# A change to a kernel

A Trainium2 kernel in raw Bass. Each change is traced through the code before it is run; then its result is given, and at the end why.

## The inputs

From the reference program:

~~~python
kernel_name = 'mk_adj_seq_d1_adj_512_18ca49'
_drawn_inputs = setup_inputs
def setup_inputs(seed: int = 0):
    np.random.seed(seed)
    _w = jnp.asarray
    def _rec_inputs():
        import jax
        import jax.numpy as jnp
        _gk = jax.random.key(seed)
        x = -0.0005207 + 1.001 * jax.random.normal(jax.random.fold_in(_gk, 1), (8192, 512), jnp.float32)
        _a = jax.random.bernoulli(jax.random.fold_in(_gk, 2), 0.00195312, (8192, 8192))
        adj = _a.astype(jnp.int32)
        return x, adj
    x, adj = _rec_inputs()
    def _L0_gnn_setup():
        import jax, jax.numpy as jnp
        import numpy as np
        N, DIM = (4096, 512)
        F_OUT = DIM // 8
        HID = int(DIM * 2.0)
        ALPHA = 0.2
        MASK_VAL = -9000000000000000.0
        def _layernorm(x, g, b, eps=1e-05):
            mu = x.mean(-1, keepdims=True)
            var = ((x - mu) ** 2).mean(-1, keepdims=True)
            return (x - mu) * jax.lax.rsqrt(var + eps) * g + b
        key = jax.random.key(seed)
        ks = jax.random.split(key, 8)
        x = jax.random.normal(ks[0], (N, DIM), jnp.float32)
        adj = jax.random.randint(ks[1], (N, N), 0, 2, jnp.int32)
        W = jax.random.normal(ks[2], (DIM, F_OUT), jnp.float32) * 0.1
        a = jax.random.normal(ks[3], (2 * F_OUT, 1), jnp.float32) * 0.1
        fc_w = jax.random.normal(ks[4], (DIM, F_OUT), jnp.float32) * 0.1
        fc_b = jnp.zeros((DIM,), jnp.float32)
        ln1_g = jnp.ones((DIM,), jnp.float32)
        ln1_b = jnp.zeros((DIM,), jnp.float32)
        ln2_g = jnp.ones((DIM,), jnp.float32)
        ln2_b = jnp.zeros((DIM,), jnp.float32)
        fc1_w = jax.random.normal(ks[5], (HID, DIM), jnp.float32) * 0.05
        fc1_b = jnp.zeros((HID,), jnp.float32)
        fc2_w = jax.random.normal(ks[6], (DIM, HID), jnp.float32) * 0.05
        fc2_b = jnp.zeros((DIM,), jnp.float32)
        return dict(x=x, adj=adj, W=W, a=a, fc_w=fc_w, fc_b=fc_b, ln1_g=ln1_g, ln1_b=ln1_b, ln2_g=ln2_g, ln2_b=ln2_b, fc1_w=fc1_w, fc1_b=fc1_b, fc2_w=fc2_w, fc2_b=fc2_b)
    _L0_gnn_all = _L0_gnn_setup()
    _L0_gnn_in = {k: v for k, v in _L0_gnn_all.items() if k in ('W', 'a', 'fc_w', 'fc_b', 'ln1_g', 'ln1_b', 'ln2_g', 'ln2_b', 'fc1_w', 'fc1_b', 'fc2_w', 'fc2_b', )}
    del _L0_gnn_all
    return {
        "x": x,
        "adj": adj,
        "L0_gnn_W": _L0_gnn_in["W"],
        "L0_gnn_a": _L0_gnn_in["a"],
        "L0_gnn_fc_w": _L0_gnn_in["fc_w"],
        "L0_gnn_fc_b": _L0_gnn_in["fc_b"],
        "L0_gnn_ln1_g": _L0_gnn_in["ln1_g"],
        "L0_gnn_ln1_b": _L0_gnn_in["ln1_b"],
        "L0_gnn_ln2_g": _L0_gnn_in["ln2_g"],
        "L0_gnn_ln2_b": _L0_gnn_in["ln2_b"],
        "L0_gnn_fc1_w": _L0_gnn_in["fc1_w"],
        "L0_gnn_fc1_b": _L0_gnn_in["fc1_b"],
        "L0_gnn_fc2_w": _L0_gnn_in["fc2_w"],
        "L0_gnn_fc2_b": _L0_gnn_in["fc2_b"],
    }
def setup_inputs(seed=0):
    import zlib
    import numpy as np
    out = dict(_drawn_inputs(seed))
    spreads = {'L0_gnn_fc_b': (0.0, 0.1),
     'L0_gnn_ln1_g': (1.0, 0.2),
     'L0_gnn_ln1_b': (0.0, 0.1),
     'L0_gnn_ln2_g': (1.0, 0.2),
     'L0_gnn_ln2_b': (0.0, 0.1),
     'L0_gnn_fc1_b': (0.0, 0.1),
     'L0_gnn_fc2_b': (0.0, 0.1)}
    factors = {}
    for name, (base, spread) in spreads.items():
        noise = np.random.default_rng([zlib.crc32(name.encode()), seed]).standard_normal(out[name].shape)
        drawn = base * np.exp(spread * noise) if base else spread * noise
        out[name] = jnp.asarray(drawn.astype(out[name].dtype))
    for name, factor in factors.items():
        out[name] = (out[name] * factor).astype(out[name].dtype)
    return out
~~~

## The kernel

This version passes the check below. Parts that the changes do not touch are left out, as marked.

~~~python
from contextlib import ExitStack
import concourse.bass as bass
from concourse import mybir
F32 = mybir.dt.float32
F32R = mybir.dt.float32r
BF16 = mybir.dt.bfloat16
I32 = mybir.dt.int32
I8 = mybir.dt.int8
U8 = mybir.dt.uint8
U32 = mybir.dt.uint32
FP8 = mybir.dt.float8e4
ALU = mybir.AluOpType
ACT = mybir.ActivationFunctionType
AX_X = mybir.AxisListType.X
RMAX = bass.bass_isa.ReduceOp.max
P = 128
Q = 32
SLOPE = 0.2
EPS = 1e-5
HEADROOM = 48.0
EDGE_BYTE = 0x40
EDGE_WORD = 0x40404040
class Steps:
    def __init__(self, eng, sem, before):
        self.eng, self.sem, self.n = eng, sem, before
    def did(self, ins):
        ins.then_inc(self.sem, 1)
        self.n = self.n + 1
    def wait(self):
        self.eng.wait_ge(self.sem, self.n)
def gat_layer(nc, x, adj, W, a, fc_wT, fc_b, ln1_g, ln1_b, ln2_g, ln2_b, fc1_wT, fc1_b, fc2_wT, fc2_b, out):
    N, D = x.shape
    F = W.shape[1]
    HID = fc1_wT.shape[1]
    KC = D // P
    HC = HID // P
    C1 = F + 1
    PART = 3 * C1
    NB = N // 512
    SUB = 4
    NBL = 16
    STG = 4
# ... lines 43 to 54 stand in the diff
    with ExitStack() as ctx:
        def sb(name, shape, dt):
# ... lines 57 to 65 stand in the diff
        fcl = sb("fcl", [P, D], F32R)
        adj_ring = sb("adj_ring", [P, RING, 2048], I32)
        byte_ring = sb("byte_ring", [P, BYTES, 2048], U8)
        edges = sb("edges", [P, 2, 2048], U32)
        signs = sb("signs", [P, CR, 512], U32)
# ... lines 71 to 78 stand in the diff
        srows = sb("srows", [P, 2, 512], F32)
        hcat = sb("hcat", [P, SUB, P], F32R)
        hT = sb("hT", [P, SUB * P], F32R)
        biases = sb("biases", [P, 2, D], F32)
        ident = sb("ident", [P, P], F32)
# ... lines 84 to 87 left out
        nd_tab = sb("nd_tab", [P, NT], F32)
        u_tab = sb("u_tab", [P, NT, 2], F32)
        ab_tab = sb("ab_tab", [P, NT, 2], F32)
# ... lines 91 to 95 left out
        rstd = sb("rstd", [P, 2, 4], F32)
        mv2 = sb("mv2", [P, 2, 2], F32)
        rstd2 = sb("rstd2", [P, 2], F32)
        mhalf = sb("mhalf", [P, 4], F32)
        eps = sb("eps", [P, 4], F32)
        dmax = sb("dmax", [P, 4], F32)
        den = sb("den", [P, 3, SUB], F32)
        acc = ctx.enter_context(nc.psum_tensor("acc", [P, SUB, 512], F32))
# ... lines 104 to 115 stand in the diff
        a_bc = srows[:, 1, 0:2 * F]
        crow = srows[:, 1, 128:194]
# ... lines 118 to 125 stand in the diff
        hp = work[:, 1804:2060].rearrange("p (s c) -> p s c", s=SUB)
        uf = [work[:, v * 1040:(v + 1) * 1040].rearrange("p (t c) -> p t c", t=16) for v in range(2)]
        eb = edges[:, :, :].bitcast(FP8).rearrange("p g (b i k) -> p g b i k", b=4, k=4)
        sbm = signs[:, :, :].bitcast(FP8).rearrange("p c (i k) -> p c i k", k=4)
        sbi = signs[:, :, :].bitcast(I8).rearrange("p c (i k) -> p c i k", k=4)
# ... lines 131 to 144 left out
        x_turned = sem("x_turned")
        xT_ready = sem("xT_ready")
        wh_done = sem("wh_done")
        wh_ready = sem("wh_ready")
        table_step = sem("table_step")
        s_stored = sem("s_stored")
        s_landed = sem("s_landed")
        dmax_ready = sem("dmax_ready")
        s_turned = sem("s_turned")
        wsum_done = sem("wsum_done")
        exps_done = sem("exps_done")
        uv_rest = sem("uv_rest")
        uv_part = sem("uv_part")
        srow_landed = sem("srow_landed")
# ... lines 159 to 164 stand in the diff
        act_signs = sem("act_signs")
        dve_signs = sem("dve_signs")
        mask_step = sem("mask_step")
        masks_used = sem("masks_used")
# ... lines 169 to 190 left out
        w_low = sem("w_low")
        c1_done = sem("c1_done")
        c1_ready = sem("c1_ready")
        CONSTS = 16 * 6
        block = ctx.enter_context(nc.Block())
        @block.sync
        def _(sp):
            def load_xin(b, u):
                for q in (0, 1):
# ... lines 200 to 205 stand in the diff
                sp.dma_start(lnc[:, i, :], v).then_inc(const_landed, 16)
            for u in range(1, 4):
                load_xin(u, u)
            sp.dma_start(b1c[:], fc1_b).then_inc(late_landed, 16)
            for i, v in enumerate((fc_b, fc2_b)):
# ... lines 211 to 248 stand in the diff
                  .then_inc(x_landed, 16)
            def store(m, p):
                sp.dma_start(out[bass.ds(m * 512 + p * 256, 256), :].rearrange("(t p) d -> p t d", p=P),
                             xrows[:, 2 * p:2 * p + 2, :]).then_inc(stored[p], 16)
            def ahead(n, j, last=False):
                if not (last and j >= 8):
                    due = 16 * n + (j + 9 - RING)
                    sp.wait_ge(bytes_ready, due)
                    load_piece(n + (j + 8) // 16, (j + 8) % 16)
                if j == 4 and not last:
# ... lines 259 to 272 stand in the diff
                    ahead(n, j, last)
                    if j == 2 and not first:
                        due = 2 * n - 3
                        sp.wait_ge(out_added, due)
                        store(n - 2, 0)
                    if j == 6:
                        due = 4 * n - 2
                        sp.wait_ge(x1_done, due)
                        load_x(n - 1, 1)
                    if j == 10 and not first:
                        due = 2 * n - 2
                        sp.wait_ge(out_added, due)
                        store(n - 2, 1)
                    if j == 13:
                        due = 4 * n
                        sp.wait_ge(x1_done, due)
# ... lines 289 to 293 left out
            sp.wait_ge(out_added, 2 * NB - 3)
            store(NB - 2, 0)
            sp.wait_ge(x1_done, 4 * NB - 2)
            load_x(NB - 1, 1)
            for p in range(2):
                if p:
                    sp.wait_ge(out_added, 2 * NB - 1)
                    store(NB - 1, 0)
                sp.wait_ge(out_added, 2 * NB - 2 + 2 * p)
                store(NB - 2 + p, 1)
            for p in range(2):
                sp.wait_ge(stored[p], 16 * NB)
        @block.gpsimd
        def _(pool):
# ... lines 308 to 313 left out
            def inverse_of(b, s, used):
                pool.wait_ge(stats_done, b + 1)
                if used:
                    pool.wait_ge(wh_ready, b - 1)
                pool.tensor_tensor(rstd[:, s, :], mv[:, s, :, 1], eps[:], ALU.add).then_inc(var_step, 1)
                pool.wait_ge(var_step, b + 1)
                pool.tensor_tensor(rstd[:, s, :], rstd[:, s, :], mhalf[:], ALU.pow).then_inc(rstd_ready, 1)
            for b in range(2):
                inverse_of(b, b, False)
# ... lines 323 to 329 stand in the diff
                    h = 2 * p + t
                    pool.wait_ge(aggr_done, 4 * m + (h + 1))
                    pool.tensor_tensor(rstd2[:, t:t + 1], mv2[:, t, 1:2], eps[:, 0:1], ALU.add).then_inc(var2_step, 1)
                    pool.wait_ge(var2_step, 4 * m + (h + 1))
                    pool.tensor_tensor(rstd2[:, t:t + 1], rstd2[:, t:t + 1], mhalf[:, 0:1], ALU.pow)\
# ... lines 335 to 339 left out
        def _(act):
            def load_xin(b, u, quarters=(2, 3)):
                for q in quarters:
# ... lines 343 to 379 stand in the diff
                for t in range(2):
                    for v in range(2):
                        act.wait_ge(uv_rest, 6 * st + 2 * t + v + 1)
                        c = PART * v + C1 * t
                        act.activation(uv[:, 16 * st:16 * st + 16, c:c + C1], uf[v], ACT.Copy).then_inc(uv_part, 1)
            def load_next(n, i, last=False):
                if not (last and i + RING >= 16):
                    done = 16 * n + (i + 1)
                    act.wait_ge(bytes_ready, done)
# ... lines 389 to 397 stand in the diff
                if b == 0:
                    act.wait_ge(srow_landed, 16 * n + 16)
                if not (16 * n + b < CR):
                    act.wait_ge(masks_used, 16 * n + (b + 1 - CR))
                for k in act_chunks(n, b):
                    last = act.activation(sbi[:, b % CR, :, k], srows[:, n % 2, :], ACT.Sign,
# ... lines 404 to 429 stand in the diff
                    act.activation(w1h[:, j // 2, 512 * (j % 2):512 * (j % 2) + 512], xrows[:, j % 4, :], ACT.Copy,
                                   scale=lnc[:, 2, j // 2:j // 2 + 1]).then_inc(w_high, 1)
                else:
                    act.activation(w2h[:, j - 8, :], xrows[:, j % 4, :], ACT.Copy).then_inc(w_high, 1)
# ... lines 434 to 456 left out
                    move_h2(m, 1, j - 14)
            def slot(n, j, halves=2, last=False):
                if j >= 1:
# ... lines 460 to 480 stand in the diff
            for j in range(16):
                slot(NB - 1, j, last=True)
            m = NB - 1
# ... lines 484 to 496 left out
        def _(pe):
            def turn_x(b, u, k):
# ... lines 499 to 501 left out
                mm.then_inc(x_turned, 1)
# ... lines 503 to 519 left out
            def piece(b, u, landed):
                pe.wait_ge(xin_landed[u], landed)
                for k in range(4):
                    if k == 3:
                        pe.wait_ge(stats_step, b + 1)
                    turn_x(b, u, k)
                    if k:
                        project_x(b, u, k - 1)
                    else:
                        project_x(b - 1, u - 1, 3)
                    if k == 0:
                        pe.wait_ge(wh_ready, b - 1)
# ... lines 532 to 544 left out
            for i in range(1, 4):
                for u in range(4):
                    piece(4 * i + u, u, 64 * i + 64)
            project_x(NBL - 1, 3, 3)
            pe.wait_ge(wh_ready, NBL)
            for g in range(8):
# ... lines 551 to 558 stand in the diff
                    pe.wait_ge(uv_rest, 6 * (b // 4) + 6)
                for s in range(SUB):
                    if b == 0 and not (n == 0):
# ... lines 562 to 576 left out
            def fc(m, p, t, to=turn[:, 1, :]):
# ... lines 578 to 583 left out
                rows = hT[:, P * (2 * p + t):P * (2 * p + t) + P]
                pe.matmul(to, rows, fch[:], start=True, stop=False)
                pe.matmul(to, rows, fcl[:], start=False, stop=True).then_inc(fc_done, 1)
# ... lines 587 to 628 left out
            def slot(n, j, halves=2):
# ... lines 630 to 645 left out
            def fc1_bias(j):
                pe.wait_ge(w_landed[j % 4], 16 * (j // 4 + 1))
                for i in range(4):
                    h = 4 * (j % 2) + i
                    mm = pe.matmul(rowp[:, 0, h:h + 1], xrows[:, j % 4, P * i:P * i + P], lnc[:, 3, j // 2:j // 2 + 1],
# ... lines 651 to 662 stand in the diff
                    slot(n, j)
            m = NB - 1
            for j in range(8):
# ... lines 666 to 694 left out
        def _(dve):
            def stats(b, i, u):
                dve.wait_ge(xin_landed[u], 64 * i + 64)
                for k in range(4):
                    last = dve.bn_stats(stat[:, k, :], xin[u][:, D * k:D * k + D])
                last.then_inc(stats_step, 1)
                dve.wait_ge(stats_step, b + 1)
                if not (b < 2):
                    dve.wait_ge(rstd_ready, b - 1)
                for k in range(4):
                    last = dve.bn_aggr(mv[:, u % 2, k, :], stat[:, k, :])
                last.then_inc(stats_done, 1)
                dve.wait_ge(stats_done, b + 1)
# ... lines 708 to 712 left out
            for i in range(2):
                prep.did(dve.tensor_tensor(wprod, wraw, a_bc[:, F * i:F * i + F].unsqueeze(1).to_broadcast([P, KC, F]),
                                           ALU.mult))
                prep.wait()
                prep.did(dve.tensor_reduce(wx[:, :, F + i:F + i + 1], wprod, AX_X, ALU.add))
                prep.wait()
            for c in range(KC):
                last = dve.tensor_scalar(b1rep[:, c, :], ones[:], lnc[:, 1, c:c + 1], None, ALU.mult)
# ... lines 721 to 726 left out
            prep.wait()
            prep.did(dve.scalar_tensor_tensor(wx, rowp[:, 1, 0:66].unsqueeze(1).to_broadcast([P, KC, F + 2]), -1.0 / D, wx,
                                              ALU.mult, ALU.add))
            def keep_wh(b, u):
                dve.wait_ge(rstd_ready, b + 1)
                dve.wait_ge(wh_done, b + 1)
                got = rowp[:, u % 2, 0:264].rearrange("p (k f) -> p k f", k=4)
                dve.tensor_tensor(wh_scaled[:, u % 2], got, rstd[:, u % 2, :].unsqueeze(2).to_broadcast([P, 4, F + 2]), ALU.mult)\
                   .then_inc(wh_step, 1)
                dve.wait_ge(wh_step, b + 1)
                dve.tensor_tensor(whs[:, bass.ds(4 * b, 4), :], wh_scaled[:, u % 2, :, 0:F],
                                  crow[:, 0:F].unsqueeze(1).to_broadcast([P, 4, F]), ALU.add)
                dve.tensor_tensor(sd_tab[:, :, bass.ds(4 * b, 4)].rearrange("p v t -> p t v"), wh_scaled[:, u % 2, :, F:F + 2],
# ... lines 740 to 785 stand in the diff
                tab.wait()
                tab.did(dve.scalar_tensor_tensor(lt_tab, t_tab, SLOPE, t_tab, ALU.mult, ALU.max))
                tab.wait()
                tab.did(dve.tensor_tensor(ab_tab[:, :, 0], t_tab, lt_tab, ALU.subtract))
                tab.did(dve.scalar_tensor_tensor(ab_tab[:, :, 1], t_tab, SLOPE, lt_tab, ALU.mult, ALU.subtract))
                tab.did(dve.tensor_reduce(wsum[:], turn[:, 1, :].rearrange("p (t f) -> p f t", f=F), AX_X, ALU.add))
            def turn_piece(n, i):
                st = i // SUB
                dve.wait_ge(bytes_ready, 16 * n + (i + 1))
                if i % SUB == 0 and not (16 * n + 4 * st < 8):
                    dve.wait_ge(masks_used, 16 * n + (4 * st - 4))
                g = 4 * (i % SUB)
                dst = edges[:, st % 2, :].rearrange("p (b g r) -> p g b r", b=4, r=Q)[:, g:g + 4, :, :]
                dve.transpose(dst, byte_ring[:, i % BYTES, :].bitcast(U32).rearrange("p (g b w) -> p g b w", g=4, b=4))\
                   .then_inc(turned, 1)
            def own_signs(n, b):
                if not (16 * n + b < CR):
                    dve.wait_ge(masks_used, 16 * n + (b + 1 - CR))
                if b == 0:
                    dve.wait_ge(srow_landed, 16 * n + 16)
                for k in range(act_chunks(n, b).start):
                    last = dve.tensor_scalar(sbu[:, b % CR, :, k], srows[:, n % 2, :], nd_tab[:, 4 * b + k:4 * b + k + 1],
                                             float(EDGE_BYTE), ALU.is_lt, ALU.mult)
                last.then_inc(dve_signs, 1)
            def masks(n, b):
                at = 32 * n + 2 * b
                st = b // 4
                e = edges[:, st % 2, 512 * (b % 4):512 * (b % 4) + 512]
                sg = signs[:, b % CR, :]
                if b % 4 == 0:
                    dve.wait_ge(turned, 16 * n + (4 * st + 4))
                dve.wait_ge(act_signs, 16 * n + (b + 1))
# ... lines 818 to 854 left out
            def split_low(j):
                dve.wait_ge(w_high, j + 1)
                raw = xrows[:, j % 4, :]
                if j < 8:
                    cols = slice(512 * (j % 2), 512 * (j % 2) + 512)
                    dve.scalar_tensor_tensor(w1l[:, j // 2, cols], raw, lnc[:, 2, j // 2:j // 2 + 1],
                                             w1h[:, j // 2, cols].bitcast(F32), ALU.mult, ALU.subtract)\
                       .then_inc(w_low, 1)
                else:
                    dve.tensor_tensor(w2l[:, j - 8, :], raw, w2h[:, j - 8, :].bitcast(F32), ALU.subtract)\
                       .then_inc(w_low, 1)
# ... lines 866 to 869 left out
            def bias_out(m, p):
                dve.wait_ge(xhat2_ready, 4 * m + (2 * p + 2))
                xr = xrows[:, 2 * p:2 * p + 2, :]
                dve.tensor_tensor(xr, xr, biases[:, 1:2, :].to_broadcast([P, 2, D]), ALU.add).then_inc(out_biased, 1)
            def add_out(m, p):
# ... lines 875 to 877 left out
                dve.tensor_tensor(xr, rowp[:, :, :], xr, ALU.add).then_inc(out_added, 1)
            def add_attention(m, p, t, of=turn[:, 1, :]):
# ... lines 880 to 886 left out
                dve.tensor_tensor(xr, of, xnext[:, t, :], ALU.add).then_inc(x1_done, 1)
# ... lines 888 to 891 left out
            def normalise2(m, p, t):
                dve.wait_ge(rstd2_ready, 4 * m + (2 * p + t + 1))
                dve.tensor_scalar(xhat[:, t, :], xrows[:, 2 * p + t, :], mv2[:, t, 0:1], rstd2[:, t:t + 1],
                                  ALU.subtract, ALU.mult).then_inc(xhat2_ready, 1)
            def low_h2(m, p, t, of=turn[:, 1, :]):
                dve.wait_ge(h2h_ready, 4 * m + (2 * p + t + 1))
                dve.tensor_tensor(h2l[:, p, :, P * t:P * t + P], of.rearrange("p (c i) -> p c i", c=KC),
                                  h2h[:, p, :, P * t:P * t + P].bitcast(F32), ALU.subtract).then_inc(h2l_ready, 1)
# ... lines 900 to 903 left out
            def slot(n, j, halves=2, last=False):
# ... lines 905 to 914 left out
                if j == 0 and halves > 1:
                    low_m(n - 2, 0, 7)
                if j == 1 and halves > 1:
# ... lines 918 to 924 stand in the diff
                        low_h2(m, 0, j - 7)
                    if j in (14, 15):
                        low_h2(m, 1, j - 14)
                if j:
                    low_m_of(j - 1)
                if halves:
                    if j in (5, 6):
# ... lines 932 to 942 stand in the diff
                        attention_rows(m, j)
                    if j in (5, 6):
                        normalise2(m, 0, j - 5)
# ... lines 946 to 951 left out
                    if j == 11:
                        bias_out(m, 0)
                if j == 2 and halves > 1:
# ... lines 955 to 986 stand in the diff
            for j in range(16):
                slot(NB - 1, j, last=True)
            m = NB - 1
# ... lines 990 to 1050 left out
~~~

## The check

Each version is built for the chip and then run in the instruction-level simulator with its race detector on. The run must end, and the outputs must be finite and agree with the reference within bounds. A version can fail by a data race, a semaphore race, a deadlock, NaN or inf, wrong values, a read of memory that it has not written, or a refusal by the build. The simulator fills memory that was never written with NaN and refuses most reads of bytes that still belong to an earlier tile.

## Change 1, to the kernel above

~~~diff
--- before.py
+++ after.py
@@ -43,12 +43,17 @@
     QC = N // 4
     NT = N // P
     RING = 2
+    EARLY = 6
+    EARLY_AFTER = {3: 0, 5: 1, 8: 2, 10: 3, 13: 4, 15: 5}
+    EARLY_BYTES = {5: 0, 7: 1, 9: 2, 11: 3, 14: 4}
+    EARLY_TURN = {6: 0, 8: 1, 10: 2, 12: 3, 15: 4}
+    EARLY_SIGNS = {10: 0, 12: 1, 13: 2, 15: 3}
     BYTES = 2
     CR = 4
-    def w_chunks(j):
-        return range(j, j + 1) if j < 12 else range(2 * j - 12, min(2 * j - 10, 16))
+    def w_chunk(n, j):
+        return {(0, j): j - 4 for j in range(4, 16)}.get((n, j), {(1, j): 11 + j for j in range(1, 5)}.get((n, j)))
     def act_chunks(n, b):
-        return range(3 if n == 0 else 1 if b in (3, 4, 5) else 2, 4)
+        return range(1 if n and b in (3, 4, 5) else 2, 4)
     EV = 14
     assert D == 512 and F == 64 and HID == 1024 and N == 8192
     s_dram = nc.dram_tensor("f_src_rows", [1, N], F32).ap()
@@ -57,9 +62,14 @@
             return ctx.enter_context(nc.sbuf_tensor(name, shape, dt))
         def sem(name):
             return ctx.enter_context(nc.semaphore(name))
+        with ExitStack() as prep:
+            whs = prep.enter_context(nc.sbuf_tensor("whs", [P, NT, F], F32))
+            xT = prep.enter_context(nc.sbuf_tensor("xT", [P, 4, 512], F32))
+            fcs = prep.enter_context(nc.sbuf_tensor("fcs", [P, D], F32))
+        h2 = sb("h2", [P, 2, 2, KC, 256], F32R)
+        w1l = sb("w1l", [P, KC, HID], F32R)
         uv = sb("uv", [P, NT, 2 * PART], BF16)
         w1h = sb("w1h", [P, KC, HID], F32R)
-        w1l = sb("w1l", [P, KC, HID], F32R)
         w2h = sb("w2h", [P, HC, D], F32R)
         w2l = sb("w2l", [P, HC, D], F32R)
         fch = sb("fch", [P, D], F32R)
@@ -71,8 +81,6 @@
         xrows = sb("xrows", [P, SUB, D], F32)
         work = sb("work", [P, 2080], F32)
         xnext = sb("xnext", [P, 2, D], F32)
-        h2h = sb("h2h", [P, 2, KC, 256], F32R)
-        h2l = sb("h2l", [P, 2, KC, 256], F32R)
         m_f = sb("m_f", [P, 2, 256], F32)
         m_h = sb("m_h", [P, 2, 256], F32R)
         m_l = sb("m_l", [P, 2, 256], F32R)
@@ -104,12 +112,13 @@
         rowp = ctx.enter_context(nc.psum_tensor("rowp", [P, 2, 512], F32))
         turn = ctx.enter_context(nc.psum_tensor("turn", [P, 2, 512], F32))
         s_tab, d_tab = sd_tab[:, 0, :], sd_tab[:, 1, :]
-        whs = edges[:, :, :].bitcast(F32).rearrange("p a b -> p (a b)").rearrange("p (t f) -> p t f", f=F)
+        h2h, h2l = h2[:, 0], h2[:, 1]
         xin = [
             adj_ring[:, 0, :].bitcast(F32), adj_ring[:, 1, :].bitcast(F32),
             xrows[:, :, :].rearrange("p a b -> p (a b)"), work[:, 0:2048],
         ]
-        xT = signs[:, :, :].bitcast(F32)
+        adj_early = uv[:].rearrange("p t c -> p (t c)").bitcast(I32)[:, 0:2048 * EARLY]\
+            .rearrange("p (s w) -> p s w", s=EARLY)
         wx = m_f[:, :, :].rearrange("p a b -> p (a b)")[:, 0:KC * 66].rearrange("p (c f) -> p c f", c=KC)
         wraw = srows[:, 0, 0:KC * F].rearrange("p (c f) -> p c f", c=KC)
         wprod = srows[:, 0, 256:512].rearrange("p (c f) -> p c f", c=KC)
@@ -118,8 +127,6 @@
         b1rep = xT[:, 3, :].rearrange("p (c m) -> p c m", c=KC)
         snat = m_f[0:NT, 0, 0:P]
         t_tab, lt_tab = m_f[:, 1, 128:128 + NT], m_f[:, 1, 192:192 + NT]
-        ef = edges[:, :, :].bitcast(F32)
-        fcs = ef[:, 1, 1536:2048]
         xhat = work[:, 0:1024].rearrange("p (t d) -> p t d", t=2)
         red = work[:, 1024:1544].rearrange("p (s v c) -> p s v c", s=SUB, v=2)
         num = work[:, 1544:1804].rearrange("p (s c) -> p s c", s=SUB)
@@ -159,6 +166,8 @@
         fc_high = sem("fc_high")
         x_biased = sem("x_biased")
         out_biased = sem("out_biased")
+        early_landed = [sem(f"early_landed{i}") for i in range(EARLY)]
+        first_s_stored = sem("first_s_stored")
         piece_landed = [sem(f"piece_landed{i}") for i in range(RING)]
         bytes_ready = sem("bytes_ready")
         turned = sem("turned")
@@ -200,6 +209,24 @@
                     sp.dma_start(xin[u][Q * q:Q * q + Q, :],
                                  x[bass.ds(QC * q + P * b, P), :].rearrange("(p k) d -> p (k d)", k=4))\
                       .then_inc(xin_landed[u], 16)
+            def adj_quarters(n, i, qs):
+                for q in qs:
+                    col = QC * q + 512 * (i // SUB)
+                    yield q, adj[bass.ds(n * 512 + (i % SUB) * P, P), col:col + 512].rearrange("(g r) c -> r g c", r=Q)
+            def load_early(i):
+                for q, rows in adj_quarters(0, i, (0, 1)):
+                    sp.dma_start(adj_early[Q * q:Q * q + Q, i, :].rearrange("r (g c) -> r g c", g=4), rows)\
+                      .then_inc(early_landed[i], 16)
+            def load_piece(n, i):
+                for q, rows in adj_quarters(n, i, (0, 1)):
+                    sp.dma_start(adj_ring[Q * q:Q * q + Q, i % RING, :].rearrange("r (g c) -> r g c", g=4), rows)\
+                      .then_inc(piece_landed[i % RING], 16)
+            def load_srows(n):
+                sp.dma_start(srows[:, n % 2, :], s_dram[0:1, bass.ds(n * 512, 512)].to_broadcast([P, 512]))\
+                  .then_inc(srow_landed, 16)
+            def s_rows_of(q, b0, b1):
+                return s_dram[0:1, QC * q + P * b0:QC * q + P * b1].rearrange("a (b p k) -> (a p) b k", p=Q, k=4), \
+                    s_tab[Q * q:Q * q + Q, 4 * b0:4 * b1].rearrange("p (b k) -> p b k", k=4)
             sp.dma_start(wraw, W.rearrange("(c p) f -> p c f", p=P)).then_inc(const_landed, 16)
             sp.dma_start(a_bc, a.to_broadcast([P, 2 * F])).then_inc(const_landed, 16)
             for i, v in enumerate((ln1_g, ln1_b, ln2_g, ln2_b)):
@@ -211,38 +238,30 @@
                 sp.dma_start(biases[:, i, :], v.to_broadcast([P, D])).then_inc(late_landed, 16)
             for h in range(2):
                 sp.dma_start(fcs[F * h:F * h + F, :], fc_wT).then_inc(late_landed, 16)
-            for i in range(1, 4):
-                for u in range(4):
-                    used = 16 * i + (4 * u - 12)
-                    sp.wait_ge(x_turned, used)
-                    load_xin(4 * i + u, u)
-            sp.wait_ge(wh_ready, NBL)
-            for q in range(4):
-                sp.dma_start(s_dram[0:1, QC * q:QC * q + QC].rearrange("a (b p k) -> (a p) b k", p=Q, k=4),
-                             s_tab[Q * q:Q * q + Q, :].rearrange("p (b k) -> p b k", k=4)).then_inc(s_stored, 16)
-            sp.wait_ge(s_stored, 64)
-            sp.dma_start(snat, s_dram.rearrange("a (t p) -> (a t) p", p=P)).then_inc(s_landed, 16)
-            def load_srows(n):
-                sp.dma_start(srows[:, n % 2, :], s_dram[0:1, bass.ds(n * 512, 512)].to_broadcast([P, 512]))\
-                  .then_inc(srow_landed, 16)
-            load_srows(0)
-            def load_piece(n, i):
-                for q in (0, 1):
-                    col = QC * q + 512 * (i // SUB)
-                    sp.dma_start(adj_ring[Q * q:Q * q + Q, i % RING, :].rearrange("r (g c) -> r g c", g=4),
-                                 adj[bass.ds(n * 512 + (i % SUB) * P, P), col:col + 512]
-                                 .rearrange("(g r) c -> r g c", r=Q)).then_inc(piece_landed[i % RING], 16)
+            load_early(0)
+            for b in range(4, NBL):
+                sp.wait_ge(x_turned, 4 * b - 12)
+                load_xin(b, b % 4)
+                if b in EARLY_AFTER:
+                    load_early(EARLY_AFTER[b])
+                if b == 9:
+                    sp.wait_ge(wh_ready, 4)
+                    sp.dma_start(*s_rows_of(0, 0, 4)).then_inc(first_s_stored, 16)
+                    sp.wait_ge(first_s_stored, 16)
+                    load_srows(0)
+            for i in range(EARLY, EARLY + RING):
+                sp.wait_ge(x_turned, 4 * (12 + i % RING) + 4)
+                load_piece(0, i)
             def load_w(j):
                 src = fc1_wT[P * (j // 2):P * (j // 2) + P, 512 * (j % 2):512 * (j % 2) + 512] if j < 8 \
                     else fc2_wT[P * (j - 8):P * (j - 8) + P, :]
                 sp.dma_start(xrows[:, j % 4, :], src).then_inc(w_landed[j % 4], 16)
-            for i in range(8):
-                if i >= RING:
-                    sp.wait_ge(bytes_ready, i - RING + 1)
-                load_piece(0, i)
-                if i == 1:
-                    for j in range(4):
-                        load_w(j)
+            sp.wait_ge(x_turned, 60)
+            for j in range(4):
+                load_w(j)
+            sp.wait_ge(wh_ready, NBL)
+            for q in range(4):
+                sp.dma_start(*s_rows_of(q, 0 if q else 4, 16)).then_inc(s_stored, 16)
             def load_x(m, p):
                 sp.dma_start(xnext[:, :, :],
                              x[bass.ds(m * 512 + p * 256, 256), :].rearrange("(t p) d -> p t d", p=P))\
@@ -259,14 +278,21 @@
                     made = 32 * n + 2
                     sp.wait_ge(mask_step, made)
                     load_srows(n + 1)
+            def next_w(n, j):
+                c = w_chunk(n, j)
+                if c is not None and c < 12:
+                    sp.wait_ge(w_low, c + 1)
+                    if c < 8:
+                        sp.wait_ge(c1_done, c + 1)
+                    load_w(c + 4)
             for j in range(16):
                 ahead(0, j)
-                for c in w_chunks(j - 1) if j else ():
-                    if c < 12:
-                        sp.wait_ge(w_low, c + 1)
-                        if c < 8:
-                            sp.wait_ge(c1_done, c + 1)
-                        load_w(c + 4)
+                if j == 1:
+                    sp.wait_ge(s_stored, 64)
+                    sp.dma_start(snat, s_dram.rearrange("a (t p) -> (a t) p", p=P)).then_inc(s_landed, 16)
+                if j:
+                    next_w(0, j - 1)
+            next_w(0, 15)
             load_x(0, 0)
             def iteration(n, first=False, last=False):
                 for j in range(16):
@@ -323,7 +349,7 @@
             for i in range(1, NBL // 2):
                 for s in range(2):
                     inverse_of(2 * i + s, s, True)
-            pool.wait_ge(table_step, 1)
+            pool.wait_ge(table_step, 2)
             pool.partition_all_reduce(dmax[:, 1:2], dmax[:, 0:1], P, RMAX).then_inc(dmax_ready, 1)
             def layer_norm(m, p):
                 for t in range(2):
@@ -343,37 +369,65 @@
                     act.dma_start(xin[u][Q * q:Q * q + Q, :],
                                   x[bass.ds(QC * q + P * b, P), :].rearrange("(p k) d -> p (k d)", k=4))\
                        .then_inc(xin_landed[u], 16)
+            def adj_quarters(n, i, qs):
+                for q in qs:
+                    col = QC * q + 512 * (i // SUB)
+                    yield q, adj[bass.ds(n * 512 + (i % SUB) * P, P), col:col + 512].rearrange("(g r) c -> r g c", r=Q)
+            def load_early(i):
+                for q, rows in adj_quarters(0, i, (2, 3)):
+                    act.dma_start(adj_early[Q * q:Q * q + Q, i, :].rearrange("r (g c) -> r g c", g=4), rows)\
+                       .then_inc(early_landed[i], 16)
             def load_piece(n, i):
-                for q in (2, 3):
-                    col = QC * q + 512 * (i // SUB)
-                    act.dma_start(adj_ring[Q * q:Q * q + Q, i % RING, :].rearrange("r (g c) -> r g c", g=4),
-                                  adj[bass.ds(n * 512 + (i % SUB) * P, P), col:col + 512]
-                                  .rearrange("(g r) c -> r g c", r=Q)).then_inc(piece_landed[i % RING], 16)
+                for q, rows in adj_quarters(n, i, (2, 3)):
+                    act.dma_start(adj_ring[Q * q:Q * q + Q, i % RING, :].rearrange("r (g c) -> r g c", g=4), rows)\
+                       .then_inc(piece_landed[i % RING], 16)
             load_xin(0, 0, quarters=(0, 2, 1, 3))
             for u in range(1, 4):
                 load_xin(u, u)
+            load_early(0)
             act.wait_ge(const_made, 1)
             act.activation(c1[:, 0:4], mhalf[:], ACT.Exp).then_inc(exp_table, 1)
             def move_xT(b, k):
                 act.wait_ge(x_turned, 4 * b + (k + 1))
                 act.activation(xT[:, k, :], turn[:, k % 2, :], ACT.Copy).then_inc(xT_ready, 1)
-            def piece(b, u, first=False, more=True):
+            def early_bytes(i, half):
+                if not half:
+                    act.wait_ge(early_landed[i], 64)
+                    if i >= BYTES:
+                        act.wait_ge(turned, i + 1 - BYTES)
+                cols = slice(1024 * half, 1024 * half + 1024)
+                done = act.activation(byte_ring[:, i % BYTES, cols].bitcast(I8), adj_early[:, i, cols], ACT.Sign,
+                                      scale=-1.0, bias=0.5)
+                if half:
+                    done.then_inc(bytes_ready, 1)
+            def early_sign(b, k):
+                if b == 0 and k == 2:
+                    act.wait_ge(srow_landed, 16)
+                if k == 2:
+                    act.wait_ge(wh_ready, b + 1)
+                done = act.activation(sbi[:, b, :, k], srows[:, 0, :], ACT.Sign, bias=d_tab[:, 4 * b + k:4 * b + k + 1])
+                if k == 3:
+                    done.then_inc(act_signs, 1)
+            def piece(b, u):
                 for k in range(4):
-                    if first and k == 3:
+                    if b == 0 and k == 3:
                         act.wait_ge(prep_sums, 1)
                     move_xT(b, k)
-                if more:
+                    if b in EARLY_BYTES and k in (0, 2):
+                        early_bytes(EARLY_BYTES[b], k // 2)
+                    if b in EARLY_SIGNS and k in (1, 3):
+                        early_sign(EARLY_SIGNS[b], 2 + k // 2)
+                if b + 4 < NBL:
                     load_xin(b + 4, u)
-            for u in range(4):
-                piece(u, u, first=(u == 0))
-            for i in range(1, 3):
-                for u in range(4):
-                    piece(4 * i + u, u)
-            for u in range(4):
-                piece(12 + u, u, more=False)
-                if u < RING:
-                    load_piece(0, u)
-            act.wait_ge(table_step, 4)
+                    if b + 4 in EARLY_AFTER:
+                        load_early(EARLY_AFTER[b + 4])
+                if b in (12, 13):
+                    load_piece(0, EARLY + b - 12)
+            for b in range(NBL):
+                piece(b, b % 4)
+            early_bytes(5, 0)
+            early_bytes(5, 1)
+            act.wait_ge(table_step, 5)
             act.activation(u_tab[:, :, 0], d_tab, ACT.Exp, bias=dmax[:, 2:3])
             act.activation(u_tab[:, :, 1], d_tab, ACT.Exp, scale=SLOPE, bias=dmax[:, 3:4]).then_inc(exps_done, 1)
             def parts(st):
@@ -389,9 +443,8 @@
                     load_piece(n + (i + RING) // 16, (i + RING) % 16)
             def to_bytes(n, i):
                 slot, at = i % RING, i % BYTES
-                act.wait_ge(piece_landed[slot], 64 * (8 * n + (i // RING + 1)))
-                if not (n * 16 + i < BYTES):
-                    act.wait_ge(turned, 16 * n + (i + 1 - BYTES))
+                act.wait_ge(piece_landed[slot], 64 * ((16 * n + i - EARLY) // RING + 1))
+                act.wait_ge(turned, 16 * n + (i + 1 - BYTES))
                 act.activation(byte_ring[:, at, :].bitcast(I8), adj_ring[:, slot, :], ACT.Sign, scale=-1.0, bias=0.5)\
                    .then_inc(bytes_ready, 1)
             def take_signs(n, b):
@@ -404,26 +457,9 @@
                                           bias=d_tab[:, 4 * b + k:4 * b + k + 1])
                 last.then_inc(act_signs, 1)
             parts(0)
+            to_bytes(0, 6)
             parts(1)
-            to_bytes(0, 0)
-            to_bytes(0, 1)
-            parts(2)
-            load_next(0, 0)
-            load_next(0, 1)
-            to_bytes(0, 2)
-            to_bytes(0, 3)
-            take_signs(0, 0)
-            load_next(0, 2)
-            load_next(0, 3)
-            take_signs(0, 1)
-            act.wait_ge(table_step, 8)
-            act.activation(ab_tab[:], ab_tab[:], ACT.Exp).then_inc(exps_done, 1)
-            take_signs(0, 2)
-            act.activation(rstd[:, 0, :], mhalf[:], ACT.Gelu)
-            to_bytes(0, 4)
-            to_bytes(0, 5)
-            parts(3)
-            load_next(0, 4)
+            to_bytes(0, 7)
             def split_high(j):
                 act.wait_ge(w_landed[j % 4], 16 * (j // 4 + 1))
                 if j < 8:
@@ -460,21 +496,30 @@
                     gelu_of_slot(n, j - 1, halves)
                 if halves:
                     chain(n - 1, j)
-                if not (last and j >= 13):
+                if not (last and j >= 13 or n == 0 and j < 1):
                     take_signs(n + (j + 3) // 16, (j + 3) % 16)
-                if not (last and j >= 11):
+                if not (last and j >= 11 or n == 0 and j < 1):
                     load_next(n + (j + 5) // 16, (j + 5) % 16, last)
-                if not (last and j >= 10):
+                if not (last and j >= 10 or n == 0 and j < 2):
                     to_bytes(n + (j + 6) // 16, (j + 6) % 16)
                 if j == 15:
                     gelu_of_slot(n, 15, halves)
             for j in range(16):
                 slot(0, j, halves=0)
-                for c in w_chunks(j):
-                    split_high(c)
-            act.wait_ge(c1_ready, 1)
+                if j in (1, 5):
+                    parts(2 + j // 4)
+                if j == 7:
+                    act.wait_ge(table_step, 9)
+                    act.activation(ab_tab[:], ab_tab[:], ACT.Exp).then_inc(exps_done, 1)
+                    act.activation(rstd[:, 0, :], mhalf[:], ACT.Gelu)
+                if w_chunk(0, j) is not None:
+                    split_high(w_chunk(0, j))
             for j in range(16):
                 slot(1, j, halves=1)
+                if w_chunk(1, j) is not None:
+                    split_high(w_chunk(1, j))
+                if j == 7:
+                    act.wait_ge(c1_ready, 1)
             for n in range(2, NB - 1):
                 for j in range(16):
                     slot(n, j)
@@ -551,8 +596,6 @@
                 mm = pe.matmul(turn[:, 1, :], ones[:], whs[:, 8 * g:8 * g + 8, :].rearrange("p t f -> p (t f)"),
                                start=(g == 0), stop=(g == 7))
             mm.then_inc(wsum_done, 1)
-            pe.wait_ge(s_landed, 16)
-            pe.transpose(turn[:, 0, 0:NT], snat, ident[0:NT, 0:NT]).then_inc(s_turned, 1)
             def attend(n, b):
                 pe.wait_ge(mask_step, 32 * n + (2 * b + 2))
                 if n == 0:
@@ -651,12 +694,18 @@
                                    start=(j == 0 and i == 0), stop=(j >= 6), skip_group_check=True)
                 mm.then_inc(c1_done, 1)
             for b in range(16):
-                if 1 <= b <= 8:
-                    fc1_bias(b - 1)
+                if 5 <= b <= 12:
+                    fc1_bias(b - 5)
+                if b == 4:
+                    pe.wait_ge(s_landed, 16)
+                    pe.transpose(turn[:, 0, 0:NT], snat, ident[0:NT, 0:NT]).then_inc(s_turned, 1)
                 attend(0, b)
-            pe.wait_ge(c1_ready, 1)
-            pe.wait_ge(w_low, 16)
             for j in range(16):
+                if j == 8:
+                    pe.wait_ge(w_low, 8)
+                if j == 9:
+                    pe.wait_ge(c1_ready, 1)
+                    pe.wait_ge(w_low, 16)
                 slot(1, j, halves=1)
             for n in range(2, NB):
                 for j in range(16):
@@ -740,46 +789,27 @@
                                   crow[:, F:F + 2].unsqueeze(1).to_broadcast([P, 4, 2]), ALU.add).then_inc(wh_ready, 1)
             def split_fc():
                 dve.wait_ge(late_landed, 16 * 5)
-                dve.tensor_copy(fch[:], fcs).then_inc(fc_high, 1)
+                dve.tensor_copy(fch[:], fcs[:]).then_inc(fc_high, 1)
                 dve.wait_ge(fc_high, 1)
-                dve.tensor_tensor(fcl[:], fcs, fch[:].bitcast(F32), ALU.subtract)
+                dve.tensor_tensor(fcl[:], fcs[:], fch[:].bitcast(F32), ALU.subtract)
             stats(1, 0, 1)
             split_fc()
-            for u in range(4):
-                stats(u + 2, (u + 2) // 4, (u + 2) % 4)
-                keep_wh(u, u)
-            for i in range(1, 3):
-                for u in range(4):
-                    b = 4 * i + u
-                    stats(b + 2, i + (u + 2) // 4, (u + 2) % 4)
-                    keep_wh(b, u)
-            for u in range(4):
-                b = 12 + u
-                if u < 2:
-                    stats(b + 2, 3, u + 2)
-                keep_wh(b, u)
-            dve.wait_ge(wh_ready, NBL)
             tab = Steps(dve, table_step, 0)
-            tab.did(dve.tensor_reduce(dmax[:, 0:1], d_tab, AX_X, ALU.max))
-            tab.did(dve.tensor_scalar(nd_tab[:], d_tab, -1.0, None, ALU.mult))
-            dve.wait_ge(dmax_ready, 1)
-            tab.did(dve.tensor_scalar(dmax[:, 2:3], dmax[:, 1:2], -1.0, HEADROOM, ALU.mult, ALU.add))
-            tab.did(dve.tensor_scalar(dmax[:, 3:4], dmax[:, 1:2], -SLOPE, HEADROOM, ALU.mult, ALU.add))
-            def uv_rows(st):
-                for t in range(3):
-                    for v in range(2):
-                        us = u_tab[:, 16 * st:16 * st + 16, v:v + 1]
-                        if t == 0:
-                            dve.tensor_copy(uf[v][:, :, F:C1], us)
-                            dve.tensor_tensor(uf[v][:, :, 0:F], whs[:, 16 * st:16 * st + 16, :],
-                                              us.to_broadcast([P, 16, F]), ALU.mult).then_inc(uv_rest, 1)
-                        else:
-                            c = PART * v + C1 * (t - 1)
-                            dve.wait_ge(uv_part, 4 * st + 2 * t + v - 1)
-                            rest = uf[v] if t == 1 else uv[:, 16 * st:16 * st + 16, c + C1:c + 2 * C1]
-                            dve.tensor_tensor(rest, uf[v], uv[:, 16 * st:16 * st + 16, c:c + C1], ALU.subtract)\
-                               .then_inc(uv_rest, 1)
-                dve.wait_ge(uv_rest, 6 * st + 6)
+            def uv_rows(st, t):
+                if t == 0 and st:
+                    dve.wait_ge(uv_rest, 6 * st)
+                for v in range(2):
+                    us = u_tab[:, 16 * st:16 * st + 16, v:v + 1]
+                    if t == 0:
+                        dve.tensor_copy(uf[v][:, :, F:C1], us)
+                        dve.tensor_tensor(uf[v][:, :, 0:F], whs[:, 16 * st:16 * st + 16, :],
+                                          us.to_broadcast([P, 16, F]), ALU.mult).then_inc(uv_rest, 1)
+                    else:
+                        c = PART * v + C1 * (t - 1)
+                        dve.wait_ge(uv_part, 4 * st + 2 * t + v - 1)
+                        rest = uf[v] if t == 1 else uv[:, 16 * st:16 * st + 16, c + C1:c + 2 * C1]
+                        dve.tensor_tensor(rest, uf[v], uv[:, 16 * st:16 * st + 16, c:c + C1], ALU.subtract)\
+                           .then_inc(uv_rest, 1)
             def row_tables():
                 dve.wait_ge(s_turned, 1)
                 tab.did(dve.tensor_scalar(t_tab, turn[:, 0, 0:NT], dmax[:, 1:2], None, ALU.add))
@@ -918,7 +948,7 @@
                     add_out(n - 2, 0)
                 if j == 9 and halves > 1:
                     add_out(n - 2, 1)
-                if not (last and j >= 13):
+                if not (last and j >= 13 or n == 0 and j < 1):
                     own_signs(n + (j + 3) // 16, (j + 3) % 16)
                 if halves:
                     if j in (7, 8):
@@ -932,11 +962,11 @@
                         add_attention(m, 0, j - 5)
                     if j in (12, 13):
                         add_attention(m, 1, j - 12)
-                if j % 4 == 0:
+                if j % 4 == 0 and not (n == 0 and j == 0):
                     turns(4, 5)
                 if j % 4 in (1, 2):
                     turns(5)
-                if not (last and j >= 14):
+                if not (last and j >= 14 or n == 0 and j < 2):
                     masks(n + (j + 2) // 16, (j + 2) % 16)
                 if halves:
                     if j < 2:
@@ -955,32 +985,55 @@
                     bias_out(m - 1, 1)
                 if j == 15:
                     sum_parts(n)
+            for b in range(NBL):
+                if b + 2 < NBL:
+                    stats(b + 2, (b + 2) // 4, (b + 2) % 4)
+                if b in EARLY_TURN:
+                    turn_piece(0, EARLY_TURN[b])
+                if b in EARLY_SIGNS:
+                    own_signs(0, EARLY_SIGNS[b])
+                keep_wh(b, b % 4)
+                if b == 3:
+                    dve.wait_ge(wh_ready, 4)
+                    tab.did(dve.tensor_scalar(nd_tab[:, 0:16], d_tab[:, 0:16], -1.0, None, ALU.mult))
+                    tab.wait()
+            dve.wait_ge(wh_ready, NBL)
+            tab.did(dve.tensor_reduce(dmax[:, 0:1], d_tab, AX_X, ALU.max))
+            tab.did(dve.tensor_scalar(nd_tab[:, 16:NT], d_tab[:, 16:NT], -1.0, None, ALU.mult))
+            dve.wait_ge(dmax_ready, 1)
+            tab.did(dve.tensor_scalar(dmax[:, 2:3], dmax[:, 1:2], -1.0, HEADROOM, ALU.mult, ALU.add))
+            tab.did(dve.tensor_scalar(dmax[:, 3:4], dmax[:, 1:2], -SLOPE, HEADROOM, ALU.mult, ALU.add))
+            masks(0, 0)
             dve.wait_ge(exps_done, 1)
-            uv_rows(0)
-            uv_rows(1)
-            dve.wait_ge(wsum_done, 1)
-            turn_piece(0, 0)
-            turn_piece(0, 1)
-            uv_rows(2)
-            turn_piece(0, 2)
-            turn_piece(0, 3)
-            own_signs(0, 0)
-            masks(0, 0)
-            row_tables()
-            own_signs(0, 1)
+            uv_rows(0, 0)
             masks(0, 1)
-            own_signs(0, 2)
-            uv_rows(3)
+            uv_rows(0, 1)
+            turn_piece(0, 5)
+            uv_rows(0, 2)
+            uv_rows(1, 0)
+            masks(0, 2)
+            uv_rows(1, 1)
+            masks(0, 3)
+            uv_rows(1, 2)
             for j in range(16):
                 slot(0, j, halves=0)
-                for c in w_chunks(j):
-                    split_low(c)
-                if j == 9:
+                if j in (1, 5):
+                    for t in range(3):
+                        uv_rows(2 + j // 4, t)
+                if j == 1:
+                    dve.wait_ge(wsum_done, 1)
+                if j == 6:
+                    row_tables()
+                if w_chunk(0, j) is not None:
+                    split_low(w_chunk(0, j))
+                if j == 14:
                     dve.wait_ge(c1_done, 8)
                     dve.tensor_tensor(c1[:], rowp[:, 0, 0:HC], b1c[:], ALU.add).then_inc(c1_ready, 1)
             dve.wait_ge(exps_done, 2)
             for j in range(16):
                 slot(1, j, halves=1)
+                if w_chunk(1, j) is not None:
+                    split_low(w_chunk(1, j))
             for n in range(2, NB - 1):
                 for j in range(16):
                     slot(n, j)
~~~

### Trace

1. The hunks in order.
- Constants: `EARLY = 6`, the early schedules, `w_chunk`, a new `act_chunks`.
- Space: `whs`, `xT`, `fcs` come from a closed `prep` stack, then `h2`, `w1l` follow; `h2h`, `h2l` become views; `adj_early` views `uv`.
- Semaphores: six `early_landed`, and `first_s_stored`.
- SP: early loads, the first s rows, pieces 6 and 7, weights after `x_turned` 60, `snat` at j = 1.
- Pool: `table_step` 2.
- ACT: early bytes and signs, `table_step` 5 and 9, new `to_bytes` counts, weight chunks into n = 1.
- PE: `snat` transpose at b = 4, `fc1_bias` at b = 5..12, later weight waits.
- DVE: `uv_rows(st, t)`, early turns and signs, skips in `slot(0, 0..1)`, moved tables.

2. Do the overlaid buffers fit and stay apart in time? `whs` takes 64·64·4 = 16384 bytes, `xT` 8192, `fcs` 2048. `h2` takes 2·2·4·256·4 = 16384, `w1l` 16384. If the freed space is handed out again in order, `h2` covers `whs`, and `w1l` covers `xT` and `fcs`. `h2` equals the old `h2h` plus `h2l`, so space does not grow. The first `w1l` write is `split_low(0)` in slot (0,4), after `wh_ready` 16, which follows every `wh_done` and thus every PE read of `xT`. `fcs` is read by DVE in `split_fc`, long before. `whs` is last read by `uv_rows(3, 0)` after slot (0,5) and by the wsum matmuls, which DVE awaits at j = 1. The `h2` writes come in n = 1. The lifetimes do not meet.

3. Does `adj_early` fit `uv`? `uv` has 64·390 = 24960 bf16, or 12480 words; 2048·6 = 12288. `parts(0)` overwrites words 0..3119 only after `early_bytes(5, 1)` and `table_step` 5. ACT reads the early slots and DVE's `uv` writes wait on `uv_part`, so they come later. Each early slot gets four DMAs, 64 counts, matching `act.wait_ge(early_landed[i], 64)`. The Trainium skill's DMA page says only the full count means landed; each slot has its own semaphore, so early completions of another slot cannot fill it.

4. Are `xin` areas free when reloaded? Piece 6 goes to ring slot 0 after `x_turned` 52, which is block 12; piece 7 after 56, block 13. PE waits `stats_step` b + 1 before k = 3, so the count also covers DVE's statistics. Weights into `xrows` wait 60, block 14. ACT issues its halves after `move_xT(12, 3)` and `move_xT(13, 3)`, the same counts.

5. The byte ring and turns. `early_bytes(2)` in piece 9 needs `turned` 1, given by DVE in b = 6; that needs `bytes_ready` 1 from ACT piece 5, k = 2. PE block 5 needs only stats from DVE iteration 3. Byte 4 in piece 14 needs `turned` 3 from b = 10; byte 5 needs `turned` 4 from b = 12. `to_bytes(0, 6)` waits 64·1 and `turned` 5; piece 8 waits 64·2 on slot 0; piece 22 gives (22−6)//2+1 = 9, its ninth load. `load_next(0, 6)` in slot (0,1) loads piece 8, and SP's `ahead(0, 0)` waits 7 for the same piece. No load is doubled or lost. The body of `turns` is left out; the old prefix of 4 with `turns(4, 5)` at j = 0 fits a new prefix of 6 with j = 0 skipped.

6. The first s rows. `s_rows_of(0, 0, 4)` stores columns 0..15 of partitions 0..31 to `s_dram` 0..511 after `wh_ready` 4. `first_s_stored` 16 is awaited before `load_srows(0)`. Does this overwrite something live? `srows[:, 0]` held `wraw` and `wprod`, read in DVE preparation before `keep_wh(0)`. `crow` lies in `srows[:, 1]`, which is loaded only after `mask_step` 2, past all of `keep_wh`. The remaining stores give four times 16, awaited before `snat` and before `load_srows(1)`. `snat` overwrites `wx` after the last projection.

7. Early signs. `nd_tab[:, 0:16]` is written after block 3, with `tab.wait()`. `own_signs(0, 0..3)` reads columns 0..13 at b = 10..15. ACT reads `d_tab` after `wh_ready` b + 1. `act_chunks(0, b)` is `range(2, 4)`, DVE takes k = 0, 1 and `early_sign` k = 2, 3: all four. Slots resume at b = 4 in j = 1, and masks at 4 in j = 2. The columns from 16 on are count 3, covered by ACT's wait for 5 before `exps_done`, which DVE awaits.

8. Table counts: 1 early `nd_tab`, 2 dmax, 3 rest, 4 and 5 shifts, 6 t, 7 lt, 8 and 9 ab, 10 wsum. Pool's 2 and ACT's 5 and 9 name the right writes.

9. `uv_rows` against `parts`. t = 1 waits `uv_part` 4st+1, 4st+2; t = 2 waits 4st+3, 4st+4. ACT wants 6st+1..6st+4, all issued beforehand. For st ≥ 1 the wait for 6st protects `uf` from reuse, and t = 2 had already awaited ACT's readings. The masks interleaved need no PE progress for four sign slots, as far as the printed release counts show; lines 818 to 854 are left out.

10. Can PE's `s_landed` wait at b = 4 close a cycle? SP's j = 1 needs `bytes_ready` 8. ACT reaches `to_bytes(0, 7)` after `parts(1)`, which needs DVE's prefix; that prefix needs no attend. `row_tables` after slot 6 needs `s_turned`, issued before attend 4. `turn[:, 0]` and wsum's `turn[:, 1]` are separate banks.

11. Weights. Chunk c is split in slot c + 4; chunks 12..15 in slots (1,1..4). SP's iteration c + 5 waits `w_low` c + 1 and, if c < 8, `c1_done` c + 1, which PE gives at b = c + 5. `load_w(4)` in iteration 5 serves PE at b = 9 and ACT in slot 8. `load_w(15)` comes from `next_w(0, 15)`. The last `xrows` weight read is slot (1,4), before `add_attention` at j = 5. `c1` is made at j = 14 after PE's b = 12. PE's masks (1,1) and (1,8) come after `c1` and after chunk 15, so later weight reads are ordered even apart from the explicit waits.

12. Weighing: no count or lifetime fails. The riskiest new access is `h2` and `w1l` written over `whs` and `xT`; the `wh_ready` chain, `wsum_done` and ACT's waits for `uv_rest` close it. What stays is the builder's treatment of tensors used after their stack closes, and the hidden mask lines. The forecast is a pass.

Verdict before the run: it passes the check (chance of passing: 81 in 100).

### Result

The version passed the check.

## Why change 1 passed

A near version read memory that it had not written, or went out of bounds:

~~~text
RuntimeError: Attempt to read data for sbuf tensor dmax (id: 49) accessed memory that's uninitialized
~~~

From that version to this one:

~~~diff
--- before.py
+++ after.py
@@ -350,5 +350,5 @@
                 for s in range(2):
                     inverse_of(2 * i + s, s, True)
-            pool.wait_ge(table_step, 1)
+            pool.wait_ge(table_step, 2)
             pool.partition_all_reduce(dmax[:, 1:2], dmax[:, 0:1], P, RMAX).then_inc(dmax_ready, 1)
             def layer_norm(m, p):
~~~

The change moves the start of the `table_step` count. `tab.did(dve.tensor_scalar(nd_tab[:, 0:16], ...))` now runs after block 3 and gives count 1. The reduction `tab.did(dve.tensor_reduce(dmax[:, 0:1], d_tab, AX_X, ALU.max))` waits for `wh_ready` at `NBL` and gives count 2.

Pool reads `dmax[:, 0:1]` in `partition_all_reduce`. Its last `inverse_of` needs `stats_done` 16, which `stats(15, ...)` gives in DVE's iteration b = 13. That comes before the reduction. The line that keeps the read right is `pool.wait_ge(table_step, 2)`.

The near version differs only there: it waits for 1. That count was already reached by the early `nd_tab` write, so nothing held Pool back until `dmax` was written. The message names `dmax` as uninitialized. It does not name the reading instruction; likely it is the `partition_all_reduce`.

The rule comes from the code and the message: a semaphore value stands for the increments before it, so a new earlier increment shifts every later number. The other waits moved too: ACT's 5 covers both shifts, and its 9 covers both `ab_tab` writes. The simulator pass says nothing about the chip; that is not run.

The trace in hindsight. The forecast was right. Step 8 decided it: its list gives 1 to the early `nd_tab` and 2 to `dmax`, and it matches Pool's 2 to that write, though it does not say what a wait for 1 would do.

Step 5 is false in "PE block 5 needs only stats": `piece` also waits for `xin_landed` and for `wh_ready` b - 1 = 4, which `keep_wh(3)` gives in iteration 3.

Step 11's "(1,1) and (1,8) come after c1 and after chunk 15" holds only when each is paired in order: `masks(1, 1)`, made in slot (0,15), comes after `c1`, and `masks(1, 8)`, made in slot (1,6), comes after chunk 15, which is split after slot (1,4). `masks(1, 1)` does not come after chunk 15.

Steps 5, 9 and 10 rested partly on left-out lines of `turns` and `masks`; step 2 guessed the reuse of the closed stack's space. The pass settles these for the simulator.

To carry over. When a change puts a new increment ahead of others on a counted semaphore, renumber every wait on it and check which write each number stands for, including waits on engines that the moved code does not run on.
